# A change to a kernel

A Trainium2 kernel in Tile for eight cores. Each change is traced through the code before it is run; then its result is given, and at the end why.

## The inputs

From the reference program:

~~~python
kernel_name = 'mk_conv_preact_d1_conv_nchw64_8447ec'
_drawn_inputs = setup_float32
def setup_float32(seed: int = 0):
    np.random.seed(seed)
    _w = jnp.asarray
    def _rec_inputs():
        import jax
        import jax.numpy as jnp
        _gk = jax.random.key(0)
        x = -0.0009438 + 1 * jax.random.normal(jax.random.fold_in(_gk, 1), (2, 64, 96, 96), jnp.float32)
        return x
    x = _rec_inputs()
    def _L0_conv_setup():
        import jax, jax.numpy as jnp
        import numpy as np
        C = 64
        def conv1x1(x, w, b):
            return jnp.einsum('bchw,oc->bohw', x, w) + b[None, :, None, None]
        key = jax.random.key(0)
        ks = jax.random.split(key, 7)
        B, H, W = (2, 96, 96)
        s = 1.0 / np.sqrt(C)
        return {'frame': jax.random.normal(ks[0], (B, C, H, W), dtype=jnp.float32), 'theta_w': jax.random.uniform(ks[1], (C, C), jnp.float32, -s, s), 'theta_b': jax.random.uniform(ks[2], (C,), jnp.float32, -s, s), 'phi_w': jax.random.uniform(ks[3], (C, C), jnp.float32, -s, s), 'phi_b': jax.random.uniform(ks[4], (C,), jnp.float32, -s, s), 'W_w': jax.random.uniform(ks[5], (C, C), jnp.float32, -s, s), 'W_b': jax.random.uniform(ks[6], (C,), jnp.float32, -s, s)}
    _L0_conv_all = _L0_conv_setup()
    _L0_conv_in = {k: v for k, v in _L0_conv_all.items() if k in ('theta_w', 'theta_b', 'phi_w', 'phi_b', 'W_w', 'W_b', )}
    del _L0_conv_all
    return {
        "x": x,
        "L0_conv_theta_w": _L0_conv_in["theta_w"],
        "L0_conv_theta_b": _L0_conv_in["theta_b"],
        "L0_conv_phi_w": _L0_conv_in["phi_w"],
        "L0_conv_phi_b": _L0_conv_in["phi_b"],
        "L0_conv_W_w": _L0_conv_in["W_w"],
        "L0_conv_W_b": _L0_conv_in["W_b"],
    }
def setup_float32(seed=0):
    import zlib
    import numpy as np
    out = dict(_drawn_inputs(seed))
    spreads = {}
    factors = {}
    for name, (base, spread) in spreads.items():
        noise = np.random.default_rng([zlib.crc32(name.encode()), seed]).standard_normal(out[name].shape)
        drawn = base * np.exp(spread * noise) if base else spread * noise
        out[name] = jnp.asarray(drawn.astype(out[name].dtype))
    for name, factor in factors.items():
        out[name] = (out[name] * factor).astype(out[name].dtype)
    return out
def setup_inputs():
    return {k: jnp.asarray(v).astype(jnp.bfloat16) for k, v in setup_float32(0).items()}
~~~

## The kernel

This version passes the check below.

~~~python
from concourse import bass, mybir
from concourse.libnrt import (
    PhysicalAddress,
    get_dma_mask_from_physical,
    logical_to_physical_core_id,
)
FP32 = mybir.dt.float32
BF16 = mybir.dt.bfloat16
I32 = mybir.dt.int32
ACT = mybir.ActivationFunctionType
ALU = mybir.AluOpType
AX = mybir.AxisListType
PE = mybir.EngineType.PE
ACTE = mybir.EngineType.Activation
DVE = mybir.EngineType.DVE
POOL = mybir.EngineType.Pool
SP = mybir.EngineType.SP
NB = 2
C = 64
N = 9216
HN = N // 2
NQ = N // 8
HQ = NQ // 2
NG = NQ // 128
STAGES = [(0, 8 * k, 8) for k in range(9)] + [(1, 8 * k, 8) for k in range(3)] + [
    (1, 24 + 4 * k, 4) for k in range(11)] + [(1, 68 + 2 * k, 2) for k in range(2)]
EPS = 1e-5
LIMIT = 1e30
NE = 7
NQUAD = 2 * N // 512
PIECES = [[(0, 512), (512, 1536), (1536, 3072), (3072, 4608)]] + [
    [(0, 1536), (1536, 3072), (3072, 4608)]] * (NQUAD - 2) + [[(NQ * k, NQ * (k + 1)) for k in range(4)]]
FIRST = [sum(len(p) for p in PIECES[:q]) for q in range(NQUAD + 1)]
ROW = (0, 1, 0)
def input_shard_spec():
    return {}
def kernel(tc, ins, outs):
    nc = tc.nc
    x = ins["x"]
    tw, tb = ins["L0_conv_theta_w"], ins["L0_conv_theta_b"]
    pw, pb = ins["L0_conv_phi_w"], ins["L0_conv_phi_b"]
    ww, wb = ins["L0_conv_W_w"], ins["L0_conv_W_b"]
    out = outs[0]
    xf = x.rearrange("b c h w -> b c (h w)")
    of = out.rearrange("b c h w -> b c (h w)")
    groups8 = [list(range(8))]
    with tc.sbuf_pool(name="const", bufs=1) as cp, \
         tc.sbuf_pool(name="small", bufs=3) as sp, \
         tc.sbuf_pool(name="ebuf", bufs=1) as ep, \
         tc.psum_pool(name="ps", bufs=1) as pp:
        def ctile(shape, dt, name):
            return cp.tile(shape, dt, name=name)
        xq = [ctile([128, HQ], BF16, f"xq{b}") for b in range(NB)]
        xd = [ctile([128, NQ], BF16, f"xd{b}") for b in range(NB)]
        xl = ctile([C, 8, 128], BF16, "xl")
        wts = ctile([C, 3, C], BF16, "wts")
        bia = ctile([C, 2], BF16, "bia")
        wbb = ctile([128, 1], BF16, "wbb")
        def load_q(b, rank):
            nc.sync.dma_start(out=xq[b][:],
                              in_=xf[b, :, rank * NQ:(rank + 1) * NQ].rearrange("c (h f) -> h c f", h=2))
        def load_d(b, rank, h):
            nc.sync.dma_start(out=xd[b][h * C:(h + 1) * C, :], in_=xf[b, :, rank * NQ:(rank + 1) * NQ])
        def load_l(lo, hi):
            nc.sync.dma_start(out=xl[:, lo:hi, :],
                              in_=xf[0].rearrange("c (r f) -> c r f", r=8)[:, lo:hi, 0:128])
        ri = ctile([128, 128], I32, "ri")
        ci = ctile([128, 128], I32, "ci")
        rj, cj, rk, ck = (sp.tile([128, 128], I32, name=f"bits{k}", bufs=1) for k in range(4))
        eq = ctile([128, 128], FP32, "eq")
        eq2 = ctile([128, 128], FP32, "eq2")
        gmat = ctile([128, 128], BF16, "gmat")
        cmat = ctile([128, 128], BF16, "cmat")
        idd = ctile([C, C], BF16, "idd")
        ident = ctile([128, 128], BF16, "ident")
        half = ctile([128, 1], FP32, "half")
        tbb = ctile([C, 128], BF16, "tbb")
        wT8 = ctile([C, 8, C], BF16, "wT8")
        SB = [pp.tile([128, 3, 512], FP32, name=f"S{k}") for k in range(2)]
        ZB = [pp.tile([128, 512], FP32, name=f"Z{p}") for p in range(2)]
        Z = [z[:, 0:HQ // 2] for z in ZB]
        UG = [[0, 1, 3, 6], [0, 3, 6]]
        u = [[ctile([128, 8, ((UG[b] + [NG])[k + 1] - UG[b][k]) * 128], BF16, f"u{b}{k}") for k in range(len(UG[b]))]
             for b in range(NB)]
        v = [ctile([128, 8, NG * C], BF16, f"v{b}") for b in range(NB)]
        xn = [ctile([C, NQ], BF16, f"xn{b}") for b in range(NB)]
        uo = [ctile([128, NQ], BF16, f"uo{b}") for b in range(NB)]
        vo = [ctile([128, NG * C], BF16, f"vo{b}") for b in range(NB)]
        def u_of(b, T):
            k, r = divmod(T, 8)
            i = max(i for i, g0 in enumerate(UG[b]) if g0 <= k)
            lo = (k - UG[b][i]) * 128
            return u[b][i], r, lo
        d_ = [dict() for _ in range(NB)]
        def stats_square(b):
            st = ctile([128, 4], FP32, f"st{b}")
            jk = [ctile([128, HQ], BF16, f"jk{b}{k}") for k in range(3)]
            lo = 480
            nc.gpsimd.memset(st[:, 1:2], 0.0)
            nc.scalar.activation(out=jk[0][:, 0:lo], in_=xq[b][:, 0:lo], func=ACT.Square, accum_out=st[:, 2:3])
            d_[b]["st"] = st, jk, lo
        def stats_sum(b):
            st, jk, lo = d_[b]["st"]
            nc.vector.tensor_scalar(out=jk[1][:], in0=xq[b][:], scalar1=1.0, scalar2=0.0, op0=ALU.mult, op1=ALU.add,
                                    accum_out=st[:, 0:1])
        def stats_rest(b):
            st, jk, lo = d_[b]["st"]
            nc.vector.scalar_tensor_tensor(out=jk[2][:, lo:HQ], in0=xq[b][:, lo:HQ], scalar=1.0, in1=xq[b][:, lo:HQ],
                                           op0=ALU.mult, op1=ALU.mult, accum_out=st[:, 3:4])
            al = ctile([128, 8, 4], FP32, f"stall{b}")
            with tc.collective(replica_groups=groups8, shared_outs=[al[:]], sems=1) as cc:
                inc = cc.remote_dma_broadcast_einops(al[:], st[:],
                                                     remote_sem=cc.sems[0], repeat="R p f -> S p R f")
                cc.wait_inc(cc.sems[0], inc, acquire=[al[:]])
            d_[b]["stall"] = al
        def stats_a(b):
            d = d_[b]
            mv = ctile([128, 2], FP32, f"mv{b}")
            nc.vector.reduce_sum(out=mv[:], in_=d["stall"][:].rearrange("p r (t k) -> p t r k", k=2), axis=AX.XY)
            hl = ctile([128, 2, 2], BF16, f"hl{b}")
            nc.vector.tensor_scalar(out=hl[:, 0, :], in0=mv[:], scalar1=2.0 / N, scalar2=None, op0=ALU.mult)
            nc.vector.scalar_tensor_tensor(out=hl[:, 1, :], in0=mv[:], scalar=2.0 / N, in1=hl[:, 0, :],
                                           op0=ALU.mult, op1=ALU.subtract)
            d["hl"] = hl
        def stats_b(b, ps, psc):
            hl = d_[b]["hl"]
            for k in range(2):
                nc.tensor.matmul(ps[:, 0:2], lhsT=gmat[:], rhs=hl[:, k, :], start=(k == 0), stop=(k == 1))
            for k in range(2):
                nc.tensor.matmul(psc, lhsT=cmat[:], rhs=hl[:, k, 0:1], start=(k == 0), stop=(k == 1))
        def stats_c(b, ps, psc):
            gs = ctile([128, 2], FP32, f"gs{b}")
            var = ctile([128, 1], FP32, f"var{b}")
            nc.vector.tensor_scalar(out=var[:], in0=ps[:, 0:1], scalar1=ps[:, 0:1], scalar2=ps[:, 1:2],
                                    op0=ALU.mult, op1=ALU.subtract)
            nc.vector.tensor_copy(out=gs[:, 0:1], in_=ps[:, 0:1])
            nc.vector.tensor_scalar(out=var[:], in0=var[:], scalar1=0.0, scalar2=EPS, op0=ALU.min, op1=ALU.subtract)
            nc.vector.tensor_copy(out=gs[:, 1:2], in_=psc)
            rstd = ctile([128, 1], FP32, f"rstd{b}")
            if b == 0:
                lnv = ctile([128, 1], FP32, "lnv")
                nc.scalar.activation(out=lnv[:], in_=var[:], func=ACT.Ln, scale=-1.0)
                nc.scalar.activation(out=rstd[:], in_=lnv[:], func=ACT.Exp, scale=-0.5)
            else:
                nc.vector.tensor_scalar(out=var[:], in0=var[:], scalar1=-1.0, scalar2=None, op0=ALU.mult)
                nc.gpsimd.tensor_tensor(out=rstd[:], in0=var[:], in1=half[:], op=ALU.pow)
            d_[b].update(gs=gs, rstd=rstd, xc=ctile([128, NQ], BF16, f"xc{b}"))
        def norm(b, out, in_, mean):
            nc.vector.tensor_scalar(out=out, in0=in_, scalar1=mean, scalar2=d_[b]["rstd"][0:in_.shape[0]],
                                    op0=ALU.subtract, op1=ALU.mult)
        def norm_l(lo, hi):
            nc.vector.tensor_scalar(out=xl[:, lo:hi, :], in0=xl[:, lo:hi, :], scalar1=d_[0]["gs"][0:C, 0:1],
                                    scalar2=None, op0=ALU.subtract)
        def norm_n(b, lo=0, hi=NQ):
            norm(b, d_[b]["xc"][:, lo:hi], xd[b][:, lo:hi], d_[b]["gs"][:, 1:2])
        def norm_o(b):
            norm(b, xn[b][:], xd[b][0:C, :], d_[b]["gs"][0:C, 0:1])
        def u_local(lo, hi, ps):
            w = (hi - lo) * 128
            nc.tensor.matmul(ps[:, 0:w], lhsT=mts[:], rhs=xl[:, lo:hi, :].rearrange("p a b -> p (a b)"),
                             start=True, stop=True)
            nc.vector.tensor_scalar(out=u[0][0][:, lo:hi, :], in0=ps[:, 0:w].rearrange("p (a b) -> p a b", b=128),
                                    scalar1=cst[:], scalar2=None, op0=ALU.add)
        def u_own(b, lo, hi, ps):
            nc.tensor.matmul(ps[:, 0:hi - lo], lhsT=mt0[:], rhs=xn[b][:, lo:hi], start=True, stop=True)
            nc.vector.tensor_scalar(out=uo[b][:, lo:hi], in0=ps[:, 0:hi - lo], scalar1=cst[:], scalar2=None, op0=ALU.add)
        def v_own(b, lo, hi, ps):
            w = (hi - lo) * C
            nc.tensor.matmul(ps[:, 0:w], lhsT=tbb[:], rhs=wT8[:, 0:hi - lo, :].rearrange("p a b -> p (a b)"),
                             start=True, stop=False)
            for k in range(lo, hi):
                nc.tensor.matmul(ps[:, (k - lo) * C:(k - lo + 1) * C], lhsT=xn[b][:, k * 128:(k + 1) * 128], rhs=pt0[:],
                                 start=False, stop=(k == hi - 1))
            nc.vector.tensor_copy(out=vo[b][:, lo * C:hi * C], in_=ps[:, 0:w])
        def spread(dst, src):
            with tc.collective(replica_groups=groups8, shared_outs=[dst[:]], sems=1) as cc:
                inc = cc.remote_dma_broadcast_einops(dst[:], src, remote_sem=cc.sems[0], repeat="R p f -> S p R f")
                cc.wait_inc(cc.sems[0], inc, acquire=[dst[:]])
        def spread_u(b, k):
            lo, w = UG[b][k] * 128, u[b][k].shape[2]
            spread(u[b][k], uo[b][:, lo:lo + w])
        def spread_v(b):
            spread(v[b], vo[b][:])
        junk = ctile([128, 512], BF16, "junk")
        def warm(n, w=512):
            for _ in range(n):
                nc.tensor.matmul(ZB[1][:, 0:w], lhsT=junk[:, 0:128], rhs=junk[:, 0:w], start=True, stop=True)
        free = list(range(NE))
        ebuf = {}
        sums = {}
        land = {}
        trees = {}
        vts = {}
        unread = [ctile([128, NQ], BF16, f"unread{k}") for k in range(3)]
        alltot = ctile([128, 2 * N // 128], FP32, "alltot")
        def quad(b, T):
            return ebuf[b, T // 4][1]
        def scores(q, i, again):
            b, Q = divmod(q, NQUAD // NB)
            if i == 0:
                jb = free.pop(0)
                ebuf[b, Q] = (jb, ep.tile([128, 4, NQ], BF16, name=f"e{jb}"))
            lo, hi = PIECES[q][i]
            sb = SB[(FIRST[q] + i) % 2]
            cuts = sorted({lo, hi} | set(range(lo, hi, 512)) | {c for c in range(0, 4 * NQ, NQ) if lo < c < hi})
            segs = list(zip(cuts, cuts[1:]))
            for _ in range(again):
                nc.tensor.matmul(sb[:, 0, :], lhsT=junk[:, 0:128], rhs=junk[:], start=True, stop=True)
            for c0, c1 in segs:
                bank, bc = divmod(c0 - lo, 512)
                r = ROW[bank]
                t, n0 = divmod(c0, NQ)
                ut, rk_, ulo = u_of(b, 4 * Q + t)
                nc.tensor.matmul(sb[:, bank, bc:bc + c1 - c0], lhsT=ut[r * C:(r + 1) * C, rk_, ulo:ulo + 128],
                                 rhs=d_[b]["xc"][r * C:(r + 1) * C, n0:n0 + c1 - c0], start=True, stop=True)
            kw = {}
            if q == NQUAD - 1:
                gz = len(STAGES) - 1
                kw = dict(accum_out=alone(gz)[:, i - 2:i - 1]) if i > 1 else {}
            nc.scalar.activation(out=ebuf[b, Q][1][:].rearrange("p a b -> p (a b)")[:, lo:hi],
                                 in_=sb[:].rearrange("p a b -> p (a b)")[:, 0:hi - lo], func=ACT.Exp, **kw)
        def alone(g):
            if g not in sums:
                sums[g] = sp.tile([128, STAGES[g][2]], FP32, bufs=3, name=f"sums{STAGES[g][2]}")
            return sums[g]
        def total_of(src, dst):
            w = src.shape[-1]
            buf = unread.pop(0)
            unread.append(buf)
            nc.vector.tensor_scalar(out=buf[:, 0:w], in0=src, scalar1=1.0, scalar2=0.0, op0=ALU.mult, op1=ALU.add,
                                    accum_out=dst)
        def sum_tile(g, t):
            b, T0, _ = STAGES[g]
            T = T0 + t
            total_of(quad(b, T)[:, T % 4, :], alone(g)[:, t:t + 1])
        def halve(g, t):
            b, T0, _ = STAGES[g]
            T = T0 + t
            w = NQ // 2
            tp = sp.tile([128, w], BF16, name="halves", bufs=3)
            e = quad(b, T)
            nc.gpsimd.tensor_tensor(out=tp[:], in0=e[:, T % 4, 0:w], in1=e[:, T % 4, w:2 * w], op=ALU.add)
            trees[g, t] = tp
        def sum_halves(g, t):
            total_of(trees[g, t][:], alone(g)[:, t:t + 1])
        def gather_sums(g):
            w = sums[g].shape[1]
            L = ctile([128, 8, w], FP32, f"land{g}")
            with tc.collective(replica_groups=groups8, shared_outs=[L[:]], sems=1) as cc:
                inc = cc.remote_dma_broadcast_einops(L[:], sums[g][:], remote_sem=cc.sems[0],
                                                     repeat="R p f -> S p R f")
                cc.wait_inc(cc.sems[0], inc, acquire=[L[:]])
            land[g] = L
        def norm_steps(g):
            st = {}
            b, T0, w = STAGES[g]
            k, r0 = divmod(T0, 8)
            first = T0 + b * N // 128
            def total():
                st["tot"] = alltot[:, first:first + w]
                nc.vector.reduce_sum(out=st["tot"], in_=land[g][:].rearrange("p r t -> p t r"), axis=AX.X)
            def recip():
                st["rec"] = sp.tile([128, w], FP32, name=f"rec{w}")
                nc.vector.reciprocal(out=st["rec"][:], in_=st["tot"])
            def scale():
                vts[g] = sp.tile([128, w, C], BF16, name=f"vt{w}")
                nc.vector.tensor_tensor(out=vts[g][:], in0=v[b][:, r0:r0 + w, k * C:(k + 1) * C],
                                        in1=st["rec"][:].unsqueeze(2).to_broadcast([128, w, C]), op=ALU.mult)
            return [total, recip, scale]
        def av(g, t, p):
            b, T0, _ = STAGES[g]
            T = T0 + t
            e = quad(b, T)
            w = HQ // 2
            for h in range(2):
                lo = h * HQ + p * w
                nc.tensor.matmul(ZB[p][h * C:(h + 1) * C, 0:w], lhsT=vts[g][:, t, :], rhs=e[:, T % 4, lo:lo + w],
                                 start=False, stop=(T == N // 128 - 1))
            if T % 4 == 3 and p == 1:
                free.append(ebuf[b, T // 4][0])
        mine = [[ctile([128, HQ // 2], BF16, f"mine{b}{p}") for p in range(2)] for b in range(NB)]
        every = [ctile([128, 8, HQ // 2], BF16, f"every{k}") for k in range(4)]
        def residual(b, p):
            w = HQ // 2
            nc.tensor.matmul(Z[p], lhsT=ident[:], rhs=xq[b][:, p * w:(p + 1) * w], start=True, stop=False)
        def evac(b, p, act=False):
            if act:
                nc.scalar.activation(out=mine[b][p][:], in_=Z[p], func=ACT.Identity, bias=wbd[:])
            else:
                nc.vector.tensor_scalar(out=mine[b][p][:], in0=Z[p], scalar1=wbd[:], scalar2=None, op0=ALU.add)
        def deliver(b):
            w = HQ // 2
            pieces = [(p, h) for p in range(2) for h in range(2)]
            with tc.collective(replica_groups=groups8, shared_outs=[e[:] for e in every], sems=4,
                               alternate_barrier_sems=True) as cc:
                for arm in tc.SwitchCoreId([POOL, SP], n=256):
                    rank = arm.logical % 8
                    phys = [logical_to_physical_core_id(arm.logical - rank + r, arm.node_id_4, trn_type="TRN2")
                            for r in range(8)]
                    root = PhysicalAddress.from_phys(phys[0], node_id=arm.node_id_4)
                    for k, (p, h) in enumerate(pieces):
                        rows = slice(h * C, (h + 1) * C)
                        cc.remote_dma(every[k][rows, rank, :], mine[b][p][rows, :], remote_sem=cc.sems[k],
                                      pid=root.pnc, routing_id=root.rid,
                                      dma_engine_mask=get_dma_mask_from_physical(arm.pa.phys, phys[0]))
                    if rank:
                        continue
                    due = sum(bin(get_dma_mask_from_physical(q, phys[0])).count("1") for q in phys)
                    for k, (p, h) in enumerate(pieces):
                        rows = slice(h * C, (h + 1) * C)
                        cc.wait_inc(cc.sems[k], due, acquire=[every[k][rows]])
                    for k, (p, h) in enumerate(pieces):
                        nc.sync.dma_start(
                            out=of[b].rearrange("c (r h f) -> h c r f", r=8, h=2)[h, :, :, p * w:(p + 1) * w],
                            in_=every[k][h * C:(h + 1) * C])
        with tc.manual_schedule(engines={PE, ACTE, DVE, POOL, SP}):
            nc.gpsimd.iota(ri[:], [[0, 128]], base=0, channel_multiplier=1)
            nc.gpsimd.iota(ci[:], [[1, 128]], base=0, channel_multiplier=0)
            nc.scalar.preload_act_table_set("natural_log_exp_and_others")
            for arm in tc.SwitchCoreId([SP], n=128):
                rank = arm.logical % 8
                load_q(0, rank)
                load_l(0, 2)
                load_d(0, rank, 0)
                load_q(1, rank)
                nc.sync.dma_start(out=wts[:, 2, :], in_=ww[:, :])
                load_d(0, rank, 1)
            nc.gpsimd.dma_start(out=wts[:, 0, :], in_=tw[:, :])
            nc.gpsimd.dma_start(out=wts[:, 1, :], in_=pw[:, :])
            nc.gpsimd.dma_start(out=bia[:, 1:2], in_=pb[:].rearrange("(c o) -> c o", o=1))
            load_l(2, 8)
            nc.sync.dma_start(out=bia[:, 0:1], in_=tb[:].rearrange("(c o) -> c o", o=1))
            for h in range(2):
                nc.sync.dma_start(out=wbb[h * C:(h + 1) * C, :], in_=wb[:].rearrange("(c o) -> c o", o=1))
            for arm in tc.SwitchCoreId([SP], n=128):
                rank = arm.logical % 8
                for h in range(2):
                    load_d(1, rank, h)
            nc.vector.memset(junk[:], 0.0)
            for a, b_, k in ((rj, cj, 63), (rk, ck, 62)):
                nc.vector.tensor_scalar(out=a[:], in0=ri[:], scalar1=k, scalar2=None, op0=ALU.bitwise_and)
                nc.vector.tensor_scalar(out=b_[:], in0=ci[:], scalar1=k, scalar2=None, op0=ALU.bitwise_and)
            nc.vector.tensor_tensor(out=eq[:], in0=rj[:], in1=cj[:], op=ALU.is_equal)
            nc.vector.tensor_tensor(out=eq2[:], in0=rk[:], in1=ck[:], op=ALU.is_equal)
            nc.vector.tensor_scalar(out=cmat[:], in0=eq[:], scalar1=0.5, scalar2=None, op0=ALU.mult)
            nc.vector.tensor_scalar(out=gmat[:], in0=eq2[:], scalar1=0.25, scalar2=None, op0=ALU.mult)
            nc.vector.tensor_tensor(out=idd[:], in0=ri[0:C, 0:C], in1=ci[0:C, 0:C], op=ALU.is_equal)
            stats_square(0)
            stats_sum(0)
            stats_rest(0)
            nc.vector.memset(half[:], -0.5)
            mt0 = ctile([C, 128], BF16, "mt0")
            pt0 = ctile([C, C], BF16, "pt0")
            thd = ctile([C, 2, C], BF16, "thd")
            mts = ctile([C, 128], BF16, "mts")
            cst = ctile([128, 1], FP32, "cst")
            wbd = ctile([128, 1], FP32, "wbd")
            nc.vector.tensor_copy(out=thd[:], in_=wts[:, 0, :].unsqueeze(1).to_broadcast([C, 2, C]))
            thd = thd[:].rearrange("p a b -> p (a b)")
            warm(7)
            MP = SB[1][:, 0, :]
            nc.tensor.matmul(MP[0:C, 0:128], lhsT=wts[:, 1, :], rhs=thd, start=True, stop=True)
            nc.tensor.matmul(MP[:, 128:129], lhsT=thd, rhs=bia[:, 1:2], start=True, stop=True)
            warm(1)
            stats_a(0)
            nc.vector.tensor_copy(out=mt0[:], in_=MP[0:C, 0:128])
            nc.vector.tensor_copy(out=cst[:], in_=MP[:, 128:129])
            psc = SB[0][:, 0, 0:1]
            stats_b(0, ZB[0], psc)
            nc.tensor.matmul(SB[1][0:C, 2, 0:C], lhsT=wts[:, 2, :], rhs=idd[:], start=True, stop=True)
            warm(3)
            stats_c(0, ZB[0], psc)
            nc.vector.tensor_copy(out=wT8[:, 0, :], in_=SB[1][0:C, 2, 0:C])
            nc.tensor.matmul(SB[1][0:C, 2, 0:C], lhsT=wts[:, 0, :], rhs=wT8[:, 0, :], start=True, stop=True)
            norm_l(0, 2)
            stats_square(1)
            warm(1, 224)
            nc.vector.tensor_scalar(out=mts[:], in0=mt0[:], scalar1=d_[0]["rstd"][0:C], scalar2=None, op0=ALU.mult)
            norm_n(0)
            nc.tensor.matmul(ZB[0][:, 0:128], lhsT=mts[:], rhs=xl[:, 0, :], start=True, stop=True)
            nc.scalar.activation(out=u[0][0][:, 0, :], in_=ZB[0][:, 0:128], func=ACT.Identity, bias=cst[:])
            MU = SB[1][:, 1, :]
            u_local(1, 2, MU)
            warm(1)
            norm_l(2, 4)
            nc.vector.tensor_copy(out=pt0[:], in_=SB[1][0:C, 2, 0:C])
            norm_l(4, 8)
            def setup(slot):
                if slot == 0:
                    u_local(2, 4, ZB[0])
                    stats_sum(1)
                    norm_o(0)
                    stats_rest(1)
                elif slot == 1:
                    u_local(4, 8, ZB[1])
                    nc.gpsimd.tensor_copy(out=tbb[:], in_=bia[:, 0:1].to_broadcast([C, 128]))
                    nc.gpsimd.tensor_copy(out=wT8[:, 1:8, :], in_=wT8[:, 0, :].unsqueeze(1).to_broadcast([C, 7, C]))
                elif slot == 2:
                    u_own(0, 128, 384, ZB[0])
                    spread_u(0, 1)
                    stats_a(1)
                elif slot == 3:
                    nc.vector.tensor_tensor(out=ident[:], in0=ri[:], in1=ci[:], op=ALU.is_equal)
                    u_own(0, 384, 768, ZB[1])
                elif slot == 4:
                    u_own(0, 768, NQ, ZB[0])
                    stats_b(1, ZB[1], ZB[1][:, 2:3])
                    stats_c(1, ZB[1], ZB[1][:, 2:3])
                elif slot == 5:
                    v_own(0, 0, 8, ZB[1])
                    norm_o(1)
                elif slot == 6:
                    v_own(0, 8, 9, ZB[0])
                    spread_v(0)
                elif slot == 7:
                    u_own(1, 0, 512, ZB[1])
                elif slot == 8:
                    u_own(1, 512, 1024, ZB[0])
                elif slot == 9:
                    u_own(1, 1024, NQ, ZB[1])
                    spread_u(0, 2)
                    nc.gpsimd.tensor_copy(out=wbd[:], in_=wbb[:])
                elif slot == 10:
                    v_own(1, 0, 8, ZB[0])
                elif slot == 11:
                    v_own(1, 8, 9, ZB[1])
                elif slot in (12, 13, 14):
                    warm(1)
                elif slot == 21:
                    spread_u(0, 3)
                elif slot in (27, 33, 39):
                    spread_u(1, (slot - 27) // 6)
                elif slot == 45:
                    spread_v(1)
                elif slot in (30, 31):
                    norm_n(1, (slot - 30) * HQ, (slot - 29) * HQ)
            plan = {}
            def at(when, fn, *a):
                plan.setdefault(when, []).append(lambda: fn(*a))
            def done(b, T):
                q, j = divmod(T + b * N // 128, 4)
                return FIRST[q] + min(i for i, (_, hi) in enumerate(PIECES[q]) if hi >= (j + 1) * NQ)
            TOTAL = FIRST[NQUAD]
            last = len(STAGES) - 1
            gx, gy, gz = range(last - 2, last + 1)
            for g, (b, T0, nt) in enumerate(STAGES):
                for t in range(nt):
                    w = done(b, T0 + t)
                    if g < 3:
                        w = max(w, (3 + 1.1 * t, 11 + 0.7 * t, 16.5 + 0.6 * t)[g])
                    if g == gz:
                        continue
                    if nt == 8 and g > 4 and t == 4:
                        at(w + 0.9, halve, g, t)
                        at(w + 1.93, sum_halves, g, t)
                    else:
                        at(w + 0.9, sum_tile, g, t)
                end = done(b, T0 + nt - 1) + 1
                if g < 3:
                    end = (11.7, 17, 21.8)[g]
                at(end - 0.06, gather_sums, g)
                if g < gx:
                    for f in norm_steps(g):
                        at(end + 2.3, f)
            for g, w in ((gx, TOTAL - 2.05), (gy, TOTAL), (gz, TOTAL + 1)):
                for f in norm_steps(g):
                    at(w, f)
            for g, w in ((gx, TOTAL - 0.95), (gy, TOTAL)):
                for t in range(STAGES[g][2]):
                    for p in range(2):
                        at(w, av, g, t, p)
            for p in range(2):
                for t in range(2):
                    at(TOTAL + 2, av, gz, t, p)
                at(TOTAL + 2, evac, NB - 1, p, p == 0)
            at(TOTAL + 3, deliver, NB - 1)
            queue = []
            for g in range(gx):
                b, T0, nt = STAGES[g]
                ready = (15, 20, 25)[g] if g < 3 else done(b, T0 + nt - 1) + 4
                queue += [(ready, g, t) for t in range(nt)]
            w = 12
            while queue:
                k = 0
                lag = sum(r <= w for r, _, _ in queue)
                while queue and k < (2 if w % 3 == 2 and w != 68 or w % 3 == 0 and (lag > 9 or w > 84) else 1) and queue[0][0] <= w:
                    _, g, t = queue.pop(0)
                    b, T0, _ = STAGES[g]
                    if t == 0 and T0 == 0:
                        for p in range(2):
                            at(w - (0.1 if b else 0.9), residual, b, p)
                    for p in range(2):
                        at(min(w, TOTAL - 0.97), av, g, t, p)
                    k += 1
                    if t == 7 and g == 8:
                        for p in range(2):
                            at(w + 0.1, evac, 0, p)
                        at(w + 1, deliver, 0)
                        queue = [(max(r, w + 2), *x) for r, *x in queue]
                w += 1
            def run(lim):
                for w in sorted(k for k in plan if k <= lim):
                    for f in plan.pop(w):
                        f()
            slot = 0
            for q in range(NQUAD):
                for i in range(len(PIECES[q])):
                    scores(q, i, int(2 < slot < 15 and slot not in (6, 11) or slot in (67, 68)))
                    setup(slot)
                    run(slot + 0.5)
                    slot += 1
            run(10 ** 6)
            inr = sp.tile([128, 2 * N // 128], FP32, name="inr", bufs=1)
            inr1 = sp.tile([128, 1], FP32, name="inr1", bufs=1)
            inrb = sp.tile([128, 1], BF16, name="inrb", bufs=1)
            ones = sp.tile([128, 1], BF16, name="ones", bufs=1)
            redo = sp.tile([1, 1], I32, name="redo", bufs=1)
            nc.vector.memset(ones[:], 1.0)
            nc.vector.tensor_scalar(out=inr[:], in0=alltot[:], scalar1=LIMIT, scalar2=None, op0=ALU.is_lt)
            nc.vector.tensor_reduce(out=inr1[:], in_=inr[:], axis=AX.X, op=ALU.min)
            nc.vector.tensor_copy(out=inrb[:], in_=inr1[:])
            nc.tensor.matmul(SB[0][0:1, 0, 0:1], lhsT=inrb[:], rhs=ones[:], start=True, stop=True)
            nc.vector.tensor_scalar(out=redo[:], in0=SB[0][0:1, 0, 0:1], scalar1=127.5, scalar2=None, op0=ALU.is_lt)
        again = nc.values_load(redo[0:1, 0:1], skip_runtime_bounds_check_because="only compared with zero")
        with tc.If(again > 0):
            zsum = [ep.tile([128, HN // 2], FP32, name=f"e{k}") for k in (4, 5)]
            ub = ctile([128, 128], BF16, "ub")
            mx = ctile([128, 6], FP32, "mx")
            sm = ctile([128, 6], FP32, "sm")
            nmx = ctile([128, 1], FP32, "nmx")
            tt = ctile([128, 1], FP32, "tt")
            rr = ctile([128, 1], FP32, "rr")
            vf = ctile([128, C], BF16, "vf")
            ef = [ep.tile([128, HN], BF16, name=f"e{k}") for k in range(4)]
            xr = ef[3]
            SA = SB[0]
            def raw(i):
                for j in range(3):
                    r, blk = divmod(3 * i + j, 9)
                    nc.tensor.matmul(SA[:, j, :], lhsT=ub[r * C:(r + 1) * C, :],
                                     rhs=xr[r * C:(r + 1) * C, blk * 512:(blk + 1) * 512], start=True, stop=True)
            for b in range(NB):
                for z in zsum:
                    nc.vector.memset(z[:], 0.0)
                for h in range(2):
                    nc.sync.dma_start(out=xr[h * C:(h + 1) * C, :], in_=xf[b, :, h * HN:(h + 1) * HN])
                norm(b, xr[:], xr[:], d_[b]["gs"][:, 0:1])
                vw = v[b][:].rearrange("p r f -> p (r f)")
                with tc.For_i(0, 8, 1) as r8:
                    for k in range(NG):
                        ut, _, lo = u_of(b, 8 * k)
                        uf = ut[:].rearrange("p r f -> p (r f)")
                        nc.vector.tensor_copy(out=ub[:], in_=uf[:, bass.ds(r8 * ut.shape[2] + lo, 128)])
                        for i in range(6):
                            raw(i)
                            nc.vector.reduce_max(out=mx[:, i:i + 1], in_=SA[:].rearrange("p a b -> p (a b)"), axis=AX.X)
                        nc.vector.reduce_max(out=nmx[:], in_=mx[:], axis=AX.X)
                        nc.vector.tensor_scalar(out=nmx[:], in0=nmx[:], scalar1=-1.0, scalar2=None, op0=ALU.mult)
                        for i in range(6):
                            raw(i)
                            r, off = divmod(3 * i, 9)
                            nc.scalar.activation(out=ef[r][:, off * 512:(off + 3) * 512],
                                                 in_=SA[:].rearrange("p a b -> p (a b)"), func=ACT.Exp,
                                                 bias=nmx[:], accum_out=sm[:, i:i + 1])
                        nc.vector.reduce_sum(out=tt[:], in_=sm[:], axis=AX.X)
                        nc.vector.reciprocal(out=rr[:], in_=tt[:])
                        nc.vector.tensor_scalar(out=vf[:], in0=vw[:, bass.ds(r8 * (NG * C) + k * C, C)], scalar1=rr[:],
                                                scalar2=None, op0=ALU.mult)
                        for blk in range(12):
                            zt = ZB[blk % 2][:, 0:384]
                            zs = zsum[blk // 6][:, blk % 6 * 384:(blk % 6 + 1) * 384]
                            for r in range(2):
                                nc.tensor.matmul(zt[r * C:(r + 1) * C, :], lhsT=vf[:],
                                                 rhs=ef[r][:, blk * 384:(blk + 1) * 384], start=True, stop=True)
                            nc.vector.tensor_tensor(out=zs, in0=zt, in1=zs, op=ALU.add)
                for h in range(2):
                    nc.sync.dma_start(out=ef[0][h * C:(h + 1) * C, :], in_=xf[b, :, h * HN:(h + 1) * HN])
                for k in range(2):
                    sl = slice(k * HN // 2, (k + 1) * HN // 2)
                    nc.vector.scalar_tensor_tensor(out=ef[2][:, sl], in0=zsum[k][:], scalar=wbd[:], in1=ef[0][:, sl],
                                                   op0=ALU.add, op1=ALU.add)
                for h in range(2):
                    nc.sync.dma_start(out=of[b, :, h * HN:(h + 1) * HN], in_=ef[2][h * C:(h + 1) * C, :])
~~~

## The check

Each version is built for the chip and then run in the instruction-level simulator with its race detector on. The run must end, and the outputs must be finite and agree with the reference within bounds. A version can fail by a data race, a semaphore race, a deadlock, NaN or inf, wrong values, a read of memory that it has not written, or a refusal by the build. The simulator fills memory that was never written with NaN and refuses most reads of bytes that still belong to an earlier tile. Tile gives a tile its slot at its first write; tiles of one tag take their slots in the order in which the code first writes them, while other ready work may be reordered; a deadlock over slots is found when the kernel is built.

## Change 1, to the kernel above

~~~diff
--- before.py
+++ after.py
@@ -23,7 +23,7 @@
 HQ = NQ // 2
 NG = NQ // 128
 STAGES = [(0, 8 * k, 8) for k in range(9)] + [(1, 8 * k, 8) for k in range(3)] + [
-    (1, 24 + 4 * k, 4) for k in range(11)] + [(1, 68 + 2 * k, 2) for k in range(2)]
+    (1, 24 + 4 * k, 4) for k in range(11)] + [(1, 68, 3), (1, 71, 1)]
 EPS = 1e-5
 LIMIT = 1e30
 NE = 7
@@ -215,8 +215,8 @@
                                  rhs=d_[b]["xc"][r * C:(r + 1) * C, n0:n0 + c1 - c0], start=True, stop=True)
             kw = {}
             if q == NQUAD - 1:
-                gz = len(STAGES) - 1
-                kw = dict(accum_out=alone(gz)[:, i - 2:i - 1]) if i > 1 else {}
+                gy = len(STAGES) - 2
+                kw = dict(accum_out=(alone(gy)[:, 2:3], alone(gy + 1)[:])[i - 2]) if i > 1 else {}
             nc.scalar.activation(out=ebuf[b, Q][1][:].rearrange("p a b -> p (a b)")[:, lo:hi],
                                  in_=sb[:].rearrange("p a b -> p (a b)")[:, 0:hi - lo], func=ACT.Exp, **kw)
         def alone(g):
@@ -388,8 +388,8 @@
             def setup(slot):
                 if slot == 0:
                     u_local(2, 4, ZB[0])
+                    norm_o(0)
                     stats_sum(1)
-                    norm_o(0)
                     stats_rest(1)
                 elif slot == 1:
                     u_local(4, 8, ZB[1])
@@ -448,9 +448,9 @@
                     w = done(b, T0 + t)
                     if g < 3:
                         w = max(w, (3 + 1.1 * t, 11 + 0.7 * t, 16.5 + 0.6 * t)[g])
-                    if g == gz:
+                    if g == gz or g == gy and t == 2:
                         continue
-                    if nt == 8 and g > 4 and t == 4:
+                    if nt == 8 and g > 4 and t == 4 or g == gx and t == 2:
                         at(w + 0.9, halve, g, t)
                         at(w + 1.93, sum_halves, g, t)
                     else:
@@ -470,8 +470,7 @@
                     for p in range(2):
                         at(w, av, g, t, p)
             for p in range(2):
-                for t in range(2):
-                    at(TOTAL + 2, av, gz, t, p)
+                at(TOTAL + 2, av, gz, 0, p)
                 at(TOTAL + 2, evac, NB - 1, p, p == 0)
             at(TOTAL + 3, deliver, NB - 1)
             queue = []
~~~

### Trace

1. The diff, hunk by hunk.
- `STAGES`: the last two entries become `(1, 68, 3), (1, 71, 1)`. There are still 25 stages, so `gx, gy, gz` = 22, 23, 24. Tags `sums3`, `sums1`, `rec3`, `rec1`, `vt3`, `vt1` replace the width-2 tags, and `land23`, `land24` change width.
- `scores`: in the last quad, `accum_out` goes to `alone(gy)[:, 2:3]` for i = 2 and `alone(gy + 1)[:]` for i = 3.
- `setup(0)`: `norm_o(0)` moves ahead of `stats_sum(1)`; both are DVE work.
- Plan loop: the skip also covers `g == gy and t == 2`. The `halve`/`sum_halves` path also covers `g == gx and t == 2`. This touches tags `halves` and `sums4`, and the `unread` buffers.
- Tail: the last stage issues one `av` per p instead of two.

2. Stage shapes. For gy, `k, r0 = divmod(68, 8)` = 8, 4, so `scale` reads `v[1][:, 4:7, 512:576]`. For gz, `divmod(71, 8)` = 8, 7 gives `v[1][:, 7:8, 512:576]`. `v` is `[128, 8, 576]`, so both lie inside. `first` is 140 and 143, so `alltot` columns 140:143 and 143:144 are written once each and all 144 columns are covered. This closes.

3. Accumulator columns in `scores`. `PIECES[35]` holds four pieces of 1152 columns, so piece i is tile 68 + i.
- i = 2 is tile 70, which is gy's t = 2, and column 2 of a width-3 tile exists.
- i = 3 is tile 71, gz's only column, and `alone(24)[:]` is `[128, 1]`, the same form as before.
- The tuple evaluates both `alone` calls at i = 2. That only makes the `sums1` tile early; its slot comes at its first write, by the ACTIVATE at i = 3.
- Inside `scores`, `gy` is assigned locally and `gz` is no longer read there.

Operands are legal.

4. Are gy and gz fully summed before their gathers? `FIRST[35]` = 4 + 34·3 = 106 and `TOTAL` = 110.
- Tile 68: `done` = 106, `sum_tile` at 106.9.
- Tile 69: `done` = 107, `sum_tile` at 107.9.
- Tile 70: accumulated by the ACTIVATE of slot 108.
- `gather_sums(23)`: `end` = 109, key 108.94, run in slot 109. All three columns are written before it.
- gz: accumulated in slot 109, gathered at 109.94 by `run(10 ** 6)`.

Norm steps at 110 and 111 follow their gathers, and `av` at 110 and 112 follows those. Both stages close.

5. The `setup(0)` swap. `norm_o(0)` reads `xd[0][0:C]`, `gs0` and `rstd0`, written by `load_d(0, rank, 0)` and `stats_c(0, ...)`, both emitted earlier. It writes `xn[0]`, first read by `u_own` in slot 2. `stats_sum(1)` writes `st1[:, 0:1]`, still before the broadcast in `stats_rest(1)`. This closes.

6. The tail. Tile 71 is gz's t = 0, and `stop=(T == N // 128 - 1)` is true for it on each p. Tile 70's `av` now comes from gy, whose loop uses `range(STAGES[g][2])` = 3 at key 110. Every tile 68..71 is multiplied once per p, and `free.append` for quad 17 fires at T = 71, p = 1. This closes.

7. The new halving for gx = 22, entry `(1, 64, 4)`. Every tile sits in q = (64 + 72) // 4 = 34. `PIECES[34]` is `[(0, 1536), (1536, 3072), (3072, 4608)]` and `FIRST[34]` = 4 + 33·3 = 103.
- t = 0: needs hi ≥ 1152, so i = 0, done = 103, `sum_tile` at 103.9.
- t = 1: needs hi ≥ 2304, so i = 1, done = 104, `sum_tile` at 104.9.
- t = 2: needs hi ≥ 3456, so i = 2, done = 105, `halve` at 105.9 and `sum_halves` at 106.93.
- t = 3: needs hi ≥ 4608, so i = 2, done = 105, `sum_tile` at 105.9.

`end` = `done(1, 67) + 1` = 106, and `at(end - 0.06, gather_sums, g)` gives 105.94.

8. Does the gather follow column 2's write? `run(slot + 0.5)` walks sorted keys.
- Slot 105 stops at 105.5.
- Slot 106 runs 105.9 (`halve(22, 2)`, then `sum_tile(22, 3)`) and then 105.94 (`gather_sums(22)`).
- Key 106.93 exceeds 106.5, so `sum_halves(22, 2)` runs in slot 107.

The write `accum_out=alone(g)[:, t:t + 1]` for t = 2 is therefore traced after `cc.remote_dma_broadcast_einops(L[:], sums[g][:], ...)`, which reads all four columns. Tile builds its dependencies from traced accesses, so it would hold the later write back behind the read. It cannot move the write ahead of the read.

9. Could another write fill column 2 beforehand? `alone(22)` is made at 103.9 by `sum_tile(22, 0)`. Writers before 105.94 are `sum_tile` for t = 0, 1 and 3, each one column wide. The `halve` writes only `tp`. No memset of `sums4` exists. The `accum_out` in `scores` touches only stages 23 and 24.

Tag `sums4` has `bufs=3` and serves stages 12..22, so stage 22 takes over a slot that earlier stages such as 19 used. Column 2's bytes still belong to an earlier tile.

10. Contrast with the older halving, to check the arithmetic. For g = 5, T0 = 40: t = 4 is the first tile of quad 11, done = `FIRST[11]` = 34, so `sum_halves` is at 35.93. Tile 47 has done = 36, `end` = 37, gather at 36.94. There the sum precedes the gather by one slot, because t = 4 finishes two pieces before t = 7. In gx, t = 2 and t = 3 finish in the same piece, so that margin is absent.

11. Remaining places. `halves` with `bufs=3` has its prior users read long before stage 22. The GpSimd add reads and writes SBUF only, which is a legal place for its operands, as the Trainium skill's GPSIMD page states that PSUM is out of its reach. Growth is about 1 KiB per partition from `vt3`, `vt1` and small tags. A sum of the large tiles is roughly 206,000 bytes, against 208 KiB usable as the Trainium skill's SBUF page gives it, so about 7 KB remain.

12. Weighing. One fault stands: the broadcast of `sums[22]` reads column 2 before any write of that tile. It holds on every core and every schedule, since the traced order fixes it. No wait is missing that would make a cycle, and Tile orders the later write after the read, so a race is less likely than the refused read. Wrong totals for tile 66 would follow only if the read were let through. The forecast is a read of bytes that still hold an earlier tile's data.

Verdict before the run: it reads memory that it has not written, or goes out of bounds (chance of passing: 3 in 100).

### Result

The version read memory that it had not written, or went out of bounds.

~~~text
concourse.bass_interp.WorkerFailure: Worker process crashed during simulation: 1 (exit code 1), 2 (exit code 1), 3 (exit code 1), 4 (exit code 1), 5 (exit code 1), 8 (exit code 1)
Worker 1 raised RuntimeError: Attempt to read data for sbuf tensor sums4_4152 (id: 214) accessed memory that's potentially conflicting with
- sums4_3999 (line 224, id: 199)
~~~

## Trying a fix

Steps 8 and 9 found this fault. `sums4_4152` is stage 22's tile, whose column 2 is still unwritten at key 105.94; `sums4_3999` is likely stage 19's, which held the slot. The repair keys `sum_halves` for `gx` between 105.9 and 105.94.

~~~diff
--- before.py
+++ after.py
@@ -453,5 +453,5 @@
                     if nt == 8 and g > 4 and t == 4 or g == gx and t == 2:
                         at(w + 0.9, halve, g, t)
-                        at(w + 1.93, sum_halves, g, t)
+                        at(w + (0.93 if g == gx else 1.93), sum_halves, g, t)
                     else:
                         at(w + 0.9, sum_tile, g, t)
~~~

For tile 66 the keys become 105.9 for `halve`, 105.93 for `sum_halves` and 105.94 for `gather_sums`, so all four columns are written before the broadcast reads them. The other halved stages keep 1.93. VectorE now waits on the GpSimd add within one slot, but that add waits only on the exponentials, so no cycle forms. No tile or tag is added. What remains is a fault in stages 23 and 24 that the crash hid. Chance of passing: 91 in 100.

The patched version passed the check.

The run confirms that the check accepts all four columns of `sums4` written before the broadcast; the patched version was not run on a chip. The patch cures the fault and gives up the one-slot gap between `halve` and `sum_halves` for tile 66. The forecast's "waits only on the exponentials" is false: the add also waits for earlier use of its `halves` slot. Keying `gather_sums(22)` at 106.94 would also mend it, still ahead of 107.95.

## Why change 1 failed

The deciding rule comes from the check's text: most reads of bytes that still belong to an earlier tile are refused, this broadcast's among them; and, as step 8 says, a write traced after the read cannot supply them. Before the change gx's t = 2 took `sum_tile` at 105.9, ahead of the gather.

On a chip (not run) the code would broadcast a stale sum in column 2, and the correct one would never be sent. Tile 66's denominators would be wrong: harm, not a checker's objection.

The trace in hindsight. Steps 7, 8 and 9 decided it, and they hold. Step 9's choice of stage 19 as the earlier owner fits three slots in rotation, but the message does not name stages, so it stays likely. The result settles step 12's doubt: the read was refused, and no wrong value for tile 66 was reached. The trace named no second fault, and the patched version's pass showed none.

To carry over. When a tile's sum moves to a later two-step path in a keyed plan, compute the key of its final write and of the gather that reads it, for the stage concerned. A margin that holds for 8-tile stages can vanish where the moved tile and the stage's last tile finish in the same piece.
